# A change to a kernel

A Trainium2 kernel in raw Bass. Each change is traced through the code before it is run; then its result is given, and at the end why.

## The inputs

From the reference program:

~~~python
kernel_name = 'mk_adaln_d2_jaxref_r4_6d753e'
~~~

The reference program's inputs, by name, type and shape:

~~~text
L0_attn_X: float32 [2, 2048, 256]
L0_attn_W_q: float32 [256, 256]
L0_attn_W_k: float32 [256, 256]
L0_attn_W_v: float32 [256, 256]
L0_attn_W_o: float32 [256, 256]
L0_ffn_gate_w: float32 [8, 256]
L0_ffn_expert_w: float32 [8, 256, 256]
L0_c: float32 [2, 256]
L0_wmod: float32 [256, 1536]
L1_attn_key: float32 [512, 4, 256]
L1_attn_value: float32 [512, 4, 256]
L1_attn_u_w: float32 [512, 256]
L1_attn_u_b: float32 [512]
L1_attn_v_w: float32 [512, 256]
L1_attn_v_b: float32 [512]
L1_attn_o_w: float32 [256, 512]
L1_attn_o_b: float32 [256]
L1_attn_pos: float32 [8, 511]
L1_attn_zero: float32 [8, 1]
L1_attn_neg: float32 [8, 511]
L1_ffn_ln_w: float32 [256]
L1_ffn_Wg: float32 [256, 8]
L1_ffn_bg: float32 [8]
L1_ffn_W1a: float32 [8, 256, 1024]
L1_ffn_b1a: float32 [8, 1024]
L1_ffn_W1b: float32 [8, 256, 1024]
L1_ffn_b1b: float32 [8, 1024]
L1_ffn_W2: float32 [8, 1024, 256]
L1_ffn_b2: float32 [8, 256]
L1_c: float32 [2, 256]
L1_wmod: float32 [256, 1536]
~~~

## The kernel

This version passes the check below. Parts that the changes do not touch are left out, as marked.

~~~python
from contextlib import ExitStack
import numpy as np
import concourse.bass as bass
from concourse import mybir
F32 = mybir.dt.float32
BF16 = mybir.dt.bfloat16
I32 = mybir.dt.int32
U32 = mybir.dt.uint32
F32R = mybir.dt.float32r
ACT = mybir.ActivationFunctionType
ALU = mybir.AluOpType
AX = mybir.AxisListType
B, T, D = 2, 2048, 256
NTOK = B * T
P = 128
KT = D // P
CH = 512
TPC = CH // P
NCH = NTOK // CH
CPS = T // CH
NT = NTOK // P
# ... lines 22 to 37 left out
ST = 512
SPT = ST // P
HT = ST // 2
# ... lines 41 to 43 left out
SIZES = [ST, ST, HT, ST, ST, HT, ST, HT] * 3
NTILES = len(SIZES)
# ... lines 46 to 55 stand in the diff
class Count:
    def __init__(self, engine, sem, start=0):
        self.engine, self.sem, self.start, self.n = engine, sem, start, 0
    def add(self, instruction):
        instruction.then_inc(self.sem, 1)
        self.n += 1
    def wait(self):
        self.engine.wait_ge(self.sem, self.start + self.n)
    def step(self, instruction):
        self.add(instruction)
        self.wait()
# ... lines 67 to 70 left out
class Mem:
    of_stage, cleared = [], []
    def __init__(self, nc, stack):
        self.nc, self.stack = nc, stack
    def sb(self, name, shape, dt=F32):
        return self.stack.enter_context(self.nc.sbuf_tensor(name, shape, dt))
    def ps(self, name, shape, dt=F32):
        return self.stack.enter_context(self.nc.psum_tensor(name, shape, dt))
    def sem(self, name):
        taken = self.nc.alloc_semaphore(name)
        Mem.of_stage.append(taken)
        return taken
SA, CA, GA, SB_, CB, GB = range(6)
def guard_gates(nc, mods, own, sign, mag):
    for which in (GA, GB):
# ... lines 86 to 88 left out
        own.step(nc.vector.scalar_tensor_tensor(out=mag, in0=gate, scalar=-1.0, in1=gate,
                                                op0=ALU.mult, op1=ALU.max))
        own.step(nc.vector.tensor_scalar(mag, mag, 0.25, None, ALU.max))
        own.step(nc.vector.scalar_tensor_tensor(out=gate, in0=sign, scalar=-1.0, in1=mag,
                                                op0=ALU.add, op1=ALU.mult))
# ... lines 94 to 102 left out
    own.step(nc.vector.scalar_tensor_tensor(out=spread, in0=spread, scalar=0.25, in1=spread, op0=ALU.mult, op1=ALU.mult))
# ... lines 104 to 111 left out
    own.step(nc.vector.scalar_tensor_tensor(out=k.spread[:, :], in0=k.spread[:, :], scalar=0.25, in1=k.spread[:, :],
                                            op0=ALU.mult, op1=ALU.mult))
# ... lines 114 to 130 left out
def load_scores_rows(engine, k, s, qa, ka, loaded, groups=range(len(Q_PARTS))):
    for g in groups:
        qp, kp = Q_PARTS[g], K_PARTS[g]
        for dst, qk, part in ((qa, 0, qp), (ka, 1, kp)):
# ... lines 135 to 148 left out
        last = nc.tensor.matmul(out[:, hh, 0:width], qa[0:QROWS, hd, q0:q0 + P], ka[0:QROWS, hd, bank * CH:bank * CH + width],
                                start=True, stop=bank < c)
# ... lines 151 to 198 left out
        def rows_of(i):
            return slice(i * TPC, (i + 1) * TPC)
# ... lines 201 to 245 left out
                def add(i, qk):
                    pool.wait_ge(qk_taken, 4 * i + 2 * qk + 2)
                    if not first(i):
                        pool.wait_ge(last_part, 2 * i + qk - 1)
                    nc.gpsimd.tensor_tensor(rem[:, qk, :, :], rot[:, qk, 0, :, :], rot[:, qk, 1, :, :],
                                            ALU.add).then_inc(rot_ready, 1)
# ... lines 252 to 479 left out
def attention(nc, a, k):
    with ExitStack() as stack:
# ... lines 482 to 505 left out
        ones_set, own, recip_ready = m.sem("ones_set"), m.sem("b_own"), m.sem("recip_ready")
# ... lines 507 to 514 stand in the diff
        LOADS = 2 * len(Q_PARTS) + 1
# ... lines 516 to 604 left out
        with nc.Block(no_gpsimd_drain=True) as block:
            @block.gpsimd
            def _(pool):
# ... lines 608 to 612 left out
                def mask(s, n):
                    c, j = units[n]
                    lo = (j - TPC * c) * P
                    for h in range(HG):
                        pool.wait_ge(probs_ready, HG * (UNITS * s + n) + h + 1)
                        block_ = probs[:, (UNITS * s + n) % NPROBS, h, lo:lo + P]
                        last = nc.gpsimd.affine_select(block_, block_, pattern=[[1, P]], compare_op=ALU.is_ge, fill=0.0, base=0,
                                                       channel_multiplier=-1)
# ... lines 621 to 627 stand in the diff
                        if diag_no[n] == 2 * TPC - 1:
                            if s == 0:
                                pool.wait_ge(diag_masked, 2 * TPC)
                                for n1 in range(1, NBUF):
                                    nc.gpsimd.memset(ka[n1][QROWS:QROWS + SPLIT, :, :], 1.0).then_inc(ones_set, 1)
# ... lines 633 to 636 left out
            def _(sp):
                def place(s, buf, c):
                    n = CPS * s + c
                    sp.wait_ge(max_rows_ready, n + 1)
                    for o in range(SPLIT):
# ... lines 642 to 648 stand in the diff
                            clear_slots(at(PER_STAGE * (s - 1) + n // 3, CLEAR, CLEAR))
# ... lines 650 to 659 stand in the diff
            @block.tensor
            def _(pe):
                def maximum(s, buf, u, at_bank):
                    maximum_products(nc, k, qa[buf], ka[buf], u, p_m[:, at_bank, :, :]).then_inc(k.max_scores, 1)
                def scores(s, buf, n, h, more):
                    c, j = units[n]
                    lo = max(0, j - TPC * c) * P
# ... lines 667 to 671 left out
                def values(s, buf, n):
                    c, j = units[n]
                    lo = max(0, j - TPC * c) * P
# ... lines 675 to 856 left out
        gated = m.sb("o_gated", [P, TPC, D])
# ... lines 858 to 860 left out
        x_loaded = [m.sem(f"o_x_loaded{n}") for n in range(2)]
# ... lines 862 to 867 left out
        def rows_of(i):
            return slice(i * TPC, (i + 1) * TPC)
        with nc.Block() as block:
            @block.sync
            def _(sp):
                def load(i):
                    sp.dma_start(xin[:, i % 2, :, :],
                                 a["x"][i * CH:(i + 1) * CH, :].rearrange("(u p) d -> p u d", p=P)).then_inc(x_loaded[i % 2], 16)
                sp.dma_start(w[:, :, :], a["woT"].rearrange("(k p) n -> p k n", p=P)).then_inc(w_loaded, 16)
                load(0)
                load(1)
                sp.dma_start(ew.cT[:, :, :], a["cT1"]).then_inc(c_loaded, 16)
                sp.dma_start(ew.raw_gate[:, :, :], a["gateT"].rearrange("(k p) n -> p k n", p=P)).then_inc(e_loaded, 16)
                sp.dma_start(ew.iota[:, :], a["iota8"]).then_inc(e_loaded, 16)
                sp.dma_start(ew.raw[:, :, :], a["expertT"].rearrange("(k p) n -> p k n", p=P)).then_inc(e_loaded, 16)
                sp.dma_start(ew.wm[:, :, :], a["wmod1"].rearrange("(k p) n -> p k n", p=P)).then_inc(e_loaded, 16)
                clear_last_stage(sp)
                for i in range(2, NCH):
                    sp.wait_ge(x1_ready, i - 1)
                    load(i)
                sp.wait_ge(e_loaded, 16 * E_LOADS)
            @block.gpsimd
            def _(pool):
                pool.wait_ge(e_high, 1)
                nc.gpsimd.tensor_tensor(ew.gate[:, LO, :, :], ew.raw_gate[:, :, :], ew.gate[:, HI, :, :],
                                        ALU.subtract).then_inc(e_ready, 1)
                for bank in range(BANKS):
                    pool.wait_ge(e_high, bank + 2)
                    nc.gpsimd.tensor_tensor(ew.bank(ew.w[:, LO, :, :], bank), ew.bank(ew.raw, bank), ew.bank(ew.w[:, HI, :, :], bank),
                                            ALU.subtract).then_inc(e_ready, 1)
                pool.wait_ge(e_ready, 1 + BANKS)
# ... lines 899 to 949 left out
            def _(dve):
                nc.vector.memset(ew.ones[:, :], 1.0).then_inc(ones_set, 1)
                dve.wait_ge(ones_set, 1)
                dve.wait_ge(c_ready, 1)
                for kt in range(KT):
                    for b in range(B):
                        nc.vector.tensor_scalar(ew.cb[:, kt, b, :], ew.ones[:, :], ew.silu_c[:, kt, b:b + 1], None, ALU.mult
                                                ).then_inc(cb_ready, 1)
                for i in range(NCH):
                    dve.wait_ge(product, i + 1)
                    nc.vector.tensor_tensor(gated[:, :, :], p_o[:, i % 2, :, :], k.mod(0, i // CPS, GA),
                                            ALU.mult).then_inc(scaled, 1)
                    dve.wait_ge(x_loaded[i % 2], 16 * (i // 2 + 1))
                    dve.wait_ge(scaled, i + 1)
                    nc.vector.tensor_tensor(k.x[:, rows_of(i), :], gated[:, :, :], xin[:, i % 2, :, :], ALU.add).then_inc(x1_ready, 1)
                    dve.wait_ge(x1_ready, i + 1)
                    row_stats(nc, k, i)
def top1_experts(nc, a, k, ew):
    EPB = E0 // BANKS
    HALF = E0 // 2
    with ExitStack() as stack:
# ... lines 971 to 985 left out
        paired, half_ready, summed = m.sem("c_paired"), m.sem("c_half_ready"), m.sem("c_summed")
        own = m.sem("c_own")
# ... lines 988 to 998 left out
        with nc.Block() as block:
            @block.sync
            def _(sp):
                clear_last_stage(sp)
# ... lines 1003 to 1097 left out
            def _(dve):
# ... lines 1099 to 1144 left out
                aggregate(nc, Count(dve, own), k).then_inc(k.ve_ready, 1)
# ... lines 1146 to 1151 left out
                dve.wait_ge(mod_copied, len(halves))
# ... lines 1153 to 1159 stand in the diff
        wo = m.sb("w_o1", [P, FB1, D])
# ... lines 1161 to 1166 left out
        token_no = table[:, 2 * NTILES + 3 * E1:2 * NTILES + 3 * E1 + NT]
# ... lines 1168 to 1177 left out
        xn_all, row_ids = xn_rows[:, :, 0:D], xn_rows[:, :, D:SW]
# ... lines 1179 to 1184 left out
        best = m.sb("r_best", [P, 2, CPS, PAIR])
        same, rest = m.sb("r_same", [P, PAIR, E1]), m.sb("r_rest", [P, PAIR, E1])
        first_at, slot = m.sb("r_first_at", [P, PAIR]), m.sb("r_slot", [P, PAIR])
# ... lines 1188 to 1195 stand in the diff
        base = m.sb("r_base", [P, 2, E1])
        lone_from, lone_lin = m.sb("r_lone_from", [P, 1]), m.sb("r_lone_lin", [P, NTILES])
# ... lines 1198 to 1216 left out
        y_built, g_ready, product, taken, x3_ready = (m.sem("d_" + n) for n in ("y_built", "g_ready", "product", "taken", "x3_ready"))
        ve_ready, rstd_ready = m.sem("l_ve_ready"), m.sem("l_rstd_ready")
        n_ready, n_squared, n_ms, n_rms = m.sem("l_n_ready"), m.sem("l_n_squared"), m.sem("l_n_ms"), m.sem("l_n_rms")
# ... lines 1220 to 1226 stand in the diff
        LAST = CPS - 1
# ... lines 1228 to 1235 left out
        def rows_of(j):
            i = (j % B) * CPS + j // B
            return slice(i * TPC, (i + 1) * TPC)
        def row(tile, j, u):
# ... lines 1240 to 1242 left out
        with nc.Block(no_gpsimd_drain=True) as block:
            @block.sync
            def _(sp):
                sp.dma_start(ob_all[:, :], a["o_b"].partition_broadcast(P)).then_inc(small_loaded, 16)
                sp.dma_start(w[:, :, :], a["w_uv"].rearrange("(k p) n -> p k n", p=P)).then_inc(w_loaded, 16)
                sp.dma_start(bias[:, :], a["b_uv"]).then_inc(w_loaded, 16)
                sp.dma_start(toep[:, :, :], a["toep"]).then_inc(w_loaded, 16)
                sp.dma_start(wo[:, :, :], a["o_wT"].rearrange("(f p) n -> p f n", p=P)).then_inc(w_loaded, 16)
                sp.dma_start(ln_all[:, :], a["ln_w"].partition_broadcast(P)).then_inc(small_loaded, 16)
                sp.dma_start(w_l[:, :, :], a["Wg"].rearrange("(k p) n -> p k n", p=P)).then_inc(small_loaded, 16)
                sp.dma_start(b_l[:, :], a["bg"].partition_broadcast(P)).then_inc(small_loaded, 16)
                for dst, src in ((iota, "iota8"), (later, "before"), (ones, "ones"), (table, "tile_table")):
                    sp.dma_start(dst[:, :], a[src]).then_inc(route_loaded, 16)
                clear_last_stage(sp)
# ... lines 1257 to 1262 stand in the diff
                    pool.wait_ge(h_ms, j + 1)
                    nc.gpsimd.tensor_tensor(rms[:, 0, j % 2, :], ms[:, 0, j % 2, :], half[:, :], ALU.pow).then_inc(h_rms, 1)
                def bias_rows(j):
# ... lines 1266 to 1268 left out
                    rows = h[:, j // B % 2, j % B, :, :]
                    nc.gpsimd.tensor_tensor(rows, rows, ob_all[:, :].unsqueeze(1).to_broadcast([P, TPC, D]), ALU.add).then_inc(biased, 1)
                def deviation(j):
                    pool.wait_ge(ve_ready, j + 1)
                    nc.gpsimd.tensor_tensor(k.rstd[:, rows_of(j)], k.ve[:, rows_of(j)], k.neghalf[:, 0:TPC], ALU.pow).then_inc(rstd_ready, 1)
                def inverse_root(j):
                    pool.wait_ge(n_ms, j + 1)
                    nc.gpsimd.tensor_tensor(rms[:, 1, j % 2, :], ms[:, 1, j % 2, :], k.neghalf[:, 0:TPC], ALU.pow).then_inc(n_rms, 1)
                def scatter(g, lo, hi):
                    c, n0, n1 = groups[g]
                    size = (n1 - n0) * TPC
                    for s in range(lo, hi):
# ... lines 1281 to 1283 left out
                        pool.indirect_dma_start(out=k.x_slots[:, :],
                                                out_offset=bass.IndirectOffsetOnAxis(ap=k.slots[:, q, t:t + 1], axis=0),
                                                in_=xn_rows[:, t, :], in_offset=None).then_inc(scattered, 16)
                pool.wait_ge(ve_all, 1)
                nc.gpsimd.tensor_tensor(k.rstd[:, :], k.ve[:, :], k.neghalf[:, :], ALU.pow).then_inc(rstd_all, 1)
# ... lines 1289 to 1324 left out
            def _(act):
# ... lines 1326 to 1409 left out
                square_n(2 * LAST + 1)
# ... lines 1411 to 1418 stand in the diff
                    if which == 1:
                        pe.wait_ge(xn_ready, TPC * (j + 1))
                    else:
                        pe.wait_ge(weighed, j + 1)
# ... lines 1423 to 1508 left out
            def _(dve):
                c_own = Count(dve, own)
                def tt(out, x, y, op):
                    c_own.step(nc.vector.tensor_tensor(out, x, y, op))
                def ts(out, x, s1, s2, op1, op2=None):
                    if op2 is None:
                        c_own.step(nc.vector.tensor_scalar(out, x, s1, None, op1))
                    else:
                        c_own.step(nc.vector.tensor_scalar(out, x, s1, s2, op1, op2))
# ... lines 1518 to 1545 left out
                def weigh(j):
                    if j == 0:
                        dve.wait_ge(small_loaded, 16 * SMALL_LOADS)
                    dve.wait_ge(gn_ready, TPC * (j + 1))
                    rows = xn_all[:, rows_of(j), :]
                    nc.vector.tensor_tensor(rows, rows, ln_all[:, :].unsqueeze(1).to_broadcast([P, TPC, D]),
                                            ALU.mult).then_inc(weighed, 1)
# ... lines 1553 to 1600 left out
                def take_logits(j):
                    dve.wait_ge(logit_psum, j + 1 if j >= 2 * LAST else B * (j // B + 1))
                    nc.vector.tensor_tensor(logits[:, j // B % 2, j % B * TPC:(j % B + 1) * TPC, :], p_logits(j),
                                            b_l[:, :].unsqueeze(1).to_broadcast([P, TPC, E1]), ALU.add).then_inc(logits_taken, 1)
                def choose(g):
                    c, n0, n1 = groups[g]
                    size, lo, hi = (n1 - n0) * TPC, n0 * TPC, n1 * TPC
# ... lines 1608 to 1610 left out
                    dve.wait_ge(logits_taken, B * c + n1)
                    iota_all = iota[:, :].unsqueeze(1).to_broadcast([P, size, E1])
                    for q in range(2):
# ... lines 1614 to 1624 left out
                        if q == 0:
                            c_own.step(nc.vector.scalar_tensor_tensor(out=rest[:, 0:size, :], in0=onehot[:, 0, 0:size, :], scalar=MASKED,
# ... lines 1627 to 1632 stand in the diff
                    tt(cum[:, (g + 1) % 2, :], cum[:, g % 2, :], some[:, :], ALU.add)
                def place(g):
                    c, n0, n1 = groups[g]
# ... lines 1636 to 1640 left out
                    for q in range(2):
                        tt(same[:, 0:size, :], onehot[:, q, 0:size, :], run[:, 0:size, :], ALU.mult)
                        c_own.step(nc.vector.tensor_reduce(out=slot[:, 0:size], in_=same[:, 0:size, :], op=ALU.add, axis=AX.X))
# ... lines 1644 to 1657 stand in the diff
# ... lines 1658 to 1664 left out
                c_own.wait()
# ... lines 1666 to 1708 left out
                weigh(2 * LAST + 1)
# ... lines 1710 to 1719 stand in the diff
                ts(nhalf[:, :], count[:, :], float(HT - 1), None, ALU.add)
# ... lines 1721 to 1755 left out
                tt(owns[:, 0, :, :], owns[:, 0, :, :], owns[:, 1, :, :], ALU.add)
                tt(owns[:, 0, :, :], owns[:, 0, :, :], region_no.unsqueeze(1).to_broadcast([P, NTILES, E1]), ALU.mult)
# ... lines 1758 to 1764 stand in the diff
        NHID = LAG + 1
# ... lines 1766 to 1769 left out
# ... lines 1770 to 1777 stand in the diff
# ... lines 1778 to 1782 left out
        x_loaded = m.sem("f_x_loaded")
# ... lines 1784 to 1788 left out
# ... lines 1789 to 1801 stand in the diff
# ... lines 1802 to 1807 left out
        def last_tile(t):
            return t == NTILES - 1
        with nc.Block(no_gpsimd_drain=True) as block:
            @block.sync
            def _(sp):
# ... lines 1813 to 1831 left out
                def load(t):
# ... lines 1833 to 1839 stand in the diff
# ... lines 1840 to 1853 left out
                    if t >= 2:
                        sp.wait_ge(y_ready, t - 1)
# ... lines 1856 to 1916 left out
            def _(act):
                def round_x(t):
                    act.wait_ge(turned, t + 1)
                    nc.scalar.activation(xT[:, t % 2, HI, :, 0:SIZES[t]], p_t[:, :, 0:SIZES[t]], ACT.Copy).then_inc(xT_high, 1)
                def round_weights(t, q):
# ... lines 1922 to 1929 left out
                    else:
                        if n == 0:
                            act.wait_ge(w2_loaded[par], 16 * (t // 2 + 1))
# ... lines 1933 to 1938 stand in the diff
                for t in range(NTILES):
                    size, par = SIZES[t], t % 2
                    act.wait_ge(b_loaded[par], 16 * 2 * (t // 2 + 1))
                    for f in range(FB):
# ... lines 1943 to 1951 left out
# ... lines 1952 to 1957 stand in the diff
                            round_weights(t + 1, f - AHEAD_AT)
            @block.vector
            def _(dve):
                def rest_of_x(t):
                    size = SIZES[t]
                    dve.wait_ge(xT_high, t + 1)
                    nc.vector.tensor_tensor(xT[:, t % 2, LO, :, 0:size], p_t[:, :, 0:size], xT[:, t % 2, HI, :, 0:size],
                                            ALU.subtract).then_inc(xT_ready, 1)
# ... lines 1966 to 1985 stand in the diff
                                            ALU.subtract).then_inc(w2_ready, 1)
                def hide(t, f):
# ... lines 1988 to 1995 left out
# ... lines 1996 to 2037 stand in the diff
                            pool.wait_ge(w_high, PIECES * t + q + 1)
                            nc.gpsimd.tensor_tensor(piece_part(q, LO), piece_raw(q, t % 2), piece_part(q, HI),
# ... lines 2040 to 2089 stand in the diff
        self.identb = m.sb("identb", [P, P], BF16)
        self.masks = m.sb("masks", [P, P], BF16)
        self.mods = [None, m.sb("mods1", [P, B, 6, D])]
        self.stats = m.sb("stats", [P, NT, 6])
        self.mean, self.ve, self.rstd = m.sb("mean", [P, NT]), m.sb("ve", [P, NT]), m.sb("rstd", [P, NT])
# ... lines 2095 to 2106 stand in the diff
        def dram(name, shape, dt=F32):
# ... lines 2108 to 2114 stand in the diff
        return self.mods[layer][:, at(b, 1, 1), which, :].to_broadcast([P, TPC, D])
    def mod1(self, layer, b, which):
        return self.mods[layer][:, at(b, 1, 1), which, :].rearrange("p o d -> p (o d)")
def end_stage(nc):
    for sem in Mem.cleared:
        nc.release_semaphore(sem)
    Mem.of_stage, Mem.cleared = [], Mem.of_stage
def clear_last_stage(sp):
    for sem in Mem.cleared:
        sp.sem_clear(sem)
def program(nc, a, out):
    Mem.cleared = []
    with ExitStack() as stack:
        m = Mem(nc, stack)
        k = Kept(nc, m)
        Mem.of_stage = []
        with ExitStack() as block0:
# ... lines 2132 to 2141 left out
            with ExitStack() as both:
                ew = ExpertWeights(nc, Mem(nc, both))
                output_projection(nc, a, k, ew)
# ... lines 2145 to 2155 stand in the diff
    a = {"x": g["L0_attn_X"].reshape(NTOK, D)}
# ... lines 2157 to 2178 left out
    for size in SIZES:
        lin.append(2 * whole if size == ST else 2 * WHOLE + lone)
# ... lines 2181 to 2188 stand in the diff
    a["trig"] = np.stack([np.tile(np.cos(angle), (P // DH, 1)), np.tile(sign * np.sin(angle), (P // DH, 1))], axis=1)
# ... lines 2190 to 2192 left out
def kernel(**inputs):
    import concourse.bacc as bacc
    from concourse.bass_utils import run_bass_kernel_spmd
    nc = bacc.Bacc("TRN2", target_bir_lowering=False, num_devices=1)
# ... lines 2197 to 2203 stand in the diff
~~~

## The check

Each version is built for the chip and then run in the instruction-level simulator with its race detector on. The run must end, and the outputs must be finite and agree with the reference within bounds. A version can fail by a data race, a semaphore race, a deadlock, NaN or inf, wrong values, a read of memory that it has not written, or a refusal by the build. The simulator fills memory that was never written with NaN and refuses most reads of bytes that still belong to an earlier tile.

## Change 1, to the kernel above

~~~diff
--- before.py
+++ after.py
@@ -46,10 +46,10 @@
 assert SIZES.count(ST) == WHOLE and SIZES.count(HT) == LONE
 REGION = NTOK + ST
 NSLOT = E1 * REGION + ST
-SW = D + 2
+SW = D + 3
+TOKEN, FIRST, GAP = D, D + 1, D + 2
 CLEAR = TPC * P
-SECOND = NTOK + SPT
-YROWS = SECOND + NTOK + 1
+OUT_ROWS = NTOK + CLEAR
 PAIR = B * TPC
 HI, LO = 0, 1
 PRODUCTS = ((HI, HI), (HI, LO), (LO, HI))
@@ -507,8 +507,8 @@
         IDLE = (NS - 1 + 1) % NBUF
         sign, mag = (qa[IDLE][:, n, 0:2 * B * D].bitcast(F32).rearrange("p (b d) -> p b d", b=B) for n in range(2))
         gates_own = m.sem("b_gates_own")
-        slot_zeros = k.mods[1][:, :, :, :].rearrange("p b s d -> p (b s d)")[:, 0:CLEAR // P * SW]
-        slot_zeros_set, slots_cleared = m.sem("slot_zeros_set"), m.sem("slots_cleared")
+        slot_empty = k.mods[1][:, :, :, :].rearrange("p b s d -> p (b s d)")[:, 0:CLEAR // P * SW]
+        slot_empty_loaded, slots_cleared = m.sem("slot_empty_loaded"), m.sem("slots_cleared")
         CLEARS = NSLOT // CLEAR
         PER_STAGE = CLEARS // (NS - 2)
         assert NSLOT % CLEAR == 0 and CLEARS - PER_STAGE * (NS - 2) == 1 and 3 * PER_STAGE <= UNITS
@@ -621,7 +621,6 @@
                     last.then_inc(diag_masked, 1)
                 for s in range(1, NBUF):
                     load(s)
-                nc.gpsimd.memset(slot_zeros, 0.0).then_inc(slot_zeros_set, 1)
                 for s in range(NS):
                     for n in diag_no:
                         mask(s, n)
@@ -642,7 +641,7 @@
                         sp.dma_start(qa[buf][QROWS + o:QROWS + o + 1, :, c * CH:(c + 1) * CH],
                                      max_rows[o * HG:(o + 1) * HG, c % 2, :]).then_inc(max_placed[c % 2], 16)
                 def clear_slots(rows):
-                    sp.dma_start(k.x_slots[rows, :].rearrange("(p u) d -> p (u d)", p=P), slot_zeros).then_inc(slots_cleared, 16)
+                    sp.dma_start(k.x_slots[rows, :].rearrange("(p u) d -> p (u d)", p=P), slot_empty).then_inc(slots_cleared, 16)
                 def stage(s, buf, more, loads):
                     for n in range(UNITS):
                         if more and not first(s) and n % 3 == 0 and n // 3 < PER_STAGE:
@@ -650,10 +649,11 @@
                         turned = maxima_turned_at(s, n, more)
                         if turned:
                             place(turned[0], (buf + TURN_MAXIMA[n][1]) % NBUF, turned[1])
+                sp.dma_start(slot_empty, a["empty_slots"]).then_inc(slot_empty_loaded, 16)
                 clear_last_stage(sp)
                 for c in range(2):
                     place(0, 0, c)
-                sp.wait_ge(slot_zeros_set, 1)
+                sp.wait_ge(slot_empty_loaded, 16)
                 clear_slots(slice((CLEARS - 1) * CLEAR, CLEARS * CLEAR))
                 all_stages(sp, stage)
                 sp.wait_ge(slots_cleared, 16 * CLEARS)
@@ -1153,7 +1153,7 @@
                 for which in (CA, CB):
                     nc.vector.tensor_scalar(k.mods[1][:, :, which, :], k.mods[1][:, :, which, :], 1.0, None, ALU.add).then_inc(mods_ready, 1)
                 finish(NT - 1, 1)
-def layer1(nc, a, k):
+def layer1(nc, a, k, out):
     with ExitStack() as stack:
         m = Mem(nc, stack)
         w = m.sb("w_uv", [P, KT, 2 * F1])
@@ -1188,8 +1188,6 @@
         onehot, chosen = m.sb("r_onehot", [P, 2, PAIR, E1]), m.sb("r_chosen", [P, 2, PAIR, E1])
         some, cum = m.sb("r_some", [P, E1]), m.sb("r_cum", [P, 2, E1])
         run = m.sb("r_run", [P, PAIR, E1])
-        gap, weight_sum = m.sb("r_gap", [P, CPS, PAIR]), m.sb("r_weight_sum", [P, CPS, PAIR])
-        pair_weights = m.sb("r_pair_weights", [P, 2, CPS, PAIR])
         count_i, half_i = m.sb("r_count_i", [P, E1], I32), m.sb("r_half_i", [P, E1], I32)
         count, nhalf, both = m.sb("r_count", [P, E1]), m.sb("r_nhalf", [P, E1]), m.sb("r_both", [P, 2, E1])
         ends, start = m.sb("r_ends", [P, 2, 2, E1]), m.sb("r_start", [P, 2, E1])
@@ -1220,7 +1218,7 @@
         gn_ready, weighed = m.sem("l_gn_ready"), m.sem("l_weighed")
         logit_psum, logits_taken = m.sem("l_logit_psum"), m.sem("l_logits_taken")
         chosen_ready, counted, ranked, slots_ready = (m.sem("r_" + n) for n in ("chosen_ready", "counted", "ranked", "slots_ready"))
-        total_ready, gap_ready, exp_ready = m.sem("r_total_ready"), m.sem("r_gap_ready"), m.sem("r_exp_ready")
+        total_ready = m.sem("r_total_ready")
         scattered = k.scattered
         W_LOADS, SMALL_LOADS, ROUTE_LOADS = 4, 4, 4
         NB = 2 * B * FB1
@@ -1257,6 +1255,11 @@
                 sp.wait_ge(w_loaded, 16 * W_LOADS)
                 sp.wait_ge(small_loaded, 16 * SMALL_LOADS)
                 sp.wait_ge(route_loaded, 16 * ROUTE_LOADS)
+                for j in range(NCH):
+                    sp.wait_ge(x3_ready, j + 1)
+                    rows = rows_of(j)
+                    sp.dma_start(out[rows.start * P:rows.stop * P, :].rearrange("(u p) d -> p u d", p=P), k.x[:, rows, :]
+                                 ).then_inc(k.x3_stored, 16)
             @block.gpsimd
             def _(pool):
                 def root_mean_square(j):
@@ -1411,8 +1414,6 @@
                 copy(2, 2 * LAST)
                 scale_n(2 * LAST + 1)
                 copy(2, 2 * LAST + 1)
-                act.wait_ge(gap_ready, 1)
-                nc.scalar.activation(pair_weights[:, 1, :, :], gap[:, :, :], ACT.Exp).then_inc(exp_ready, 1)
             @block.tensor
             def _(pe):
                 def turn(which, j):
@@ -1627,6 +1628,9 @@
                                                                       in1=logits[:, c % 2, lo:hi, :], op0=ALU.mult, op1=ALU.add))
                     nc.vector.tensor_tensor(chosen[:, g % 2, 0:size, :], onehot[:, 0, 0:size, :], onehot[:, 1, 0:size, :],
                                             ALU.add).then_inc(chosen_ready, 1)
+                    gaps = row_ids[:, :, GAP - D].rearrange("p (n c u) -> p n c u", n=B, c=CPS)[:, n0:n1, c, :]
+                    best_of = [best[:, q, c, lo:hi].rearrange("p (n u) -> p n u", n=n1 - n0) for q in range(2)]
+                    c_own.add(nc.vector.tensor_tensor(gaps, best_of[1], best_of[0], ALU.subtract))
                     dve.wait_ge(chosen_ready, g + 1)
                     c_own.step(nc.vector.tensor_reduce(out=some[:, :], in_=chosen[:, g % 2, 0:size, :].rearrange("p t e -> p e t"),
                                                        op=ALU.add, axis=AX.X))
@@ -1644,14 +1648,6 @@
                         dst = k.slots[:, q, :].rearrange("p (n c u) -> p n c u", n=B, c=CPS)[:, n0:n1, c, :]
                         nc.vector.tensor_copy(dst, slot[:, 0:size].rearrange("p (n u) -> p n u", n=n1 - n0)).then_inc(slots_ready, 1)
                         dve.wait_ge(slots_ready, 2 * g + q + 1)
-                def token_weights():
-                    ts(weight_sum[:, :, :], pair_weights[:, 1, :, :], 1.0, None, ALU.add)
-                    c_own.step(nc.vector.reciprocal(pair_weights[:, 0, :, :], weight_sum[:, :, :]))
-                    tt(pair_weights[:, 1, :, :], pair_weights[:, 1, :, :], pair_weights[:, 0, :, :], ALU.mult)
-                    for q in range(2):
-                        for n in range(B):
-                            dst = k.weights[:, q, :].rearrange("p (n c u) -> p n c u", n=B, c=CPS)[:, n, :, :]
-                            c_own.add(nc.vector.tensor_copy(dst, pair_weights[:, q, :, n * TPC:(n + 1) * TPC]))
                 aggregate(nc, c_own, k).then_inc(ve_all, 1)
                 c_own.add(nc.vector.memset(cum[:, :, :], 0.0))
                 dve.wait_ge(rstd_all, 1)
@@ -1710,10 +1706,6 @@
                 place(LAST)
                 take_logits(2 * LAST + 1)
                 choose(LAST + 1)
-                c_own.wait()
-                nc.vector.tensor_tensor(gap[:, :, :], best[:, 1, :, :], best[:, 0, :, :], ALU.subtract).then_inc(gap_ready, 1)
-                dve.wait_ge(exp_ready, 1)
-                token_weights()
                 place(LAST + 1)
                 dve.wait_ge(total_ready, 1)
                 c_own.step(nc.vector.tensor_copy(count[:, :], p_total))
@@ -1758,7 +1750,7 @@
                 c_own.step(nc.vector.tensor_reduce(out=used[:, 1, :], in_=owns[:, 0, :, :], op=ALU.add, axis=AX.X))
                 c_own.step(nc.vector.tensor_copy(k.owners[:, :], used[:, 1, :]))
                 ts(k.owner_ids[:, :], used[:, 1, :], 1.0, None, ALU.add)
-def routed_experts(nc, a, k):
+def routed_experts(nc, a, k, out):
     with ExitStack() as stack:
         m = Mem(nc, stack)
         LAG = 2
@@ -1770,8 +1762,11 @@
         b1 = m.sb("f_b1", [P, 2, 2 * FB])
         b2 = m.sb("f_b2", [P, 2, D])
         x = m.sb("f_x", [P, SPT, SW])
-        second, dump = m.sb("f_second", [P, SPT]), m.sb("f_dump", [P, SPT])
-        dump_no = m.sb("f_dump_no", [P, SPT])
+        euler, gap_exp = m.sb("f_euler", [P, SPT]), m.sb("f_gap_exp", [P, SPT])
+        chosen_exp, exp_sum = m.sb("f_chosen_exp", [P, SPT]), m.sb("f_exp_sum", [P, SPT])
+        weight = m.sb("f_weight", [P, SPT])
+        batch_weight = m.sb("f_batch_weight", [P, 2, B, SPT])
+        y_gate = m.sb("f_y_gate", [P, SPT, D])
         y_to = m.sb("f_y_to", [P, 3, SPT], U32)
         xT = m.sb("f_xT", [P, 2, 2, KT, ST], F32R)
         gate = m.sb("f_gate", [P, 2, ST])
@@ -1789,13 +1784,17 @@
         gate_ready, hidden_raw = m.sem("f_gate_ready"), m.sem("f_hidden_raw")
         hidden_high, hidden_ready = m.sem("f_hidden_high"), m.sem("f_hidden_ready")
         y_ready, y_stored = m.sem("f_y_ready"), k.y_stored
-        second_ready, y_to_ready, dump_set = m.sem("f_second_ready"), m.sem("f_y_to_ready"), m.sem("f_dump_set")
+        euler_set, gap_exp_ready, weight_own = m.sem("f_euler_set"), m.sem("f_gap_exp_ready"), m.sem("f_weight_own")
+        y_to_ready, weights_ready = m.sem("f_y_to_ready"), m.sem("f_weights_ready")
+        half_gated, gate_ready_y, y_biased = m.sem("f_half_gated"), m.sem("f_gate_ready_y"), m.sem("f_y_biased")
         blocks_to = [sum(SIZES[:t]) // P for t in range(NTILES + 1)]
         pieces = [(1, 0), (2, 0), (1, 1), (1, 2), (1, 3), (2, 1)]
         PIECES, AHEAD = len(pieces), 3
         F1P, F2P = 2, FB // 2
         PIECES1, PIECES2 = FB // F1P, FB // F2P
         TURN_AT, AHEAD_AT = 3, FB - AHEAD
+        WEIGHTS_AT, GATE_AT = 4, 4
+        WEIGHT_OWN = 5
         def piece(q, one, two):
             which, n = pieces[q]
             if which == 1:
@@ -1833,7 +1832,7 @@
                     size, par = SIZES[t], t % 2
                     if t:
                         sp.wait_ge(turned, t)
-                        sp.wait_ge(y_to_ready, t)
+                        sp.wait_ge(weights_ready, t)
                     row = sp.value_load(k.rows[0:1, t:t + 1], min_val=0, max_val=NSLOT - ST)
                     sp.dma_start(x[:, 0:size // P, :], k.x_slots[bass.ds(row, size), :].rearrange("(u p) d -> p u d", p=P)
                                  ).then_inc(x_loaded, 16)
@@ -1933,6 +1932,13 @@
                         if t:
                             act.wait_ge(down_psum, FB * (t - 1) + (n + 1) * F2P)
                     nc.scalar.activation(piece_part(q, HI), piece_raw(q, par), ACT.Copy).then_inc(w_high, 1)
+                def half_gate_of_y(t):
+                    act.wait_ge(weights_ready, t + 1)
+                    if t:
+                        act.wait_ge(y_ready, t)
+                    for u in range(SIZES[t] // P):
+                        nc.scalar.activation(y_gate[:, u, :], k.mods[1][:, 0, GB, :], ACT.Copy,
+                                             scale=batch_weight[:, t % 2, 0, u:u + 1]).then_inc(half_gated, 1)
                 round_x(0)
                 for q in range(AHEAD):
                     round_weights(0, q)
@@ -1952,6 +1958,8 @@
                         nc.scalar.activation(hidden[:, (n - 1) % NHID, HI, 0:size], gate[:, f % 2, 0:size], ACT.Copy).then_inc(hidden_high, 1)
                         if f == TURN_AT and not last_tile(t):
                             round_x(t + 1)
+                        if f == TURN_AT:
+                            half_gate_of_y(t)
                         if f < PIECES - AHEAD:
                             round_weights(t, AHEAD + f)
                         if f >= AHEAD_AT and not last_tile(t):
@@ -1966,20 +1974,36 @@
                 def find_rows(t):
                     blocks = SIZES[t] // P
                     dve.wait_ge(x_loaded, 16 * t + 16)
-                    nc.vector.tensor_scalar(second[:, 0:blocks], x[:, 0:blocks, D + 1], k.owner_ids[:, t:t + 1], float(SECOND),
-                                            ALU.not_equal, ALU.mult).then_inc(second_ready, 1)
-                    nc.vector.scalar_tensor_tensor(out=dump[:, 0:blocks], in0=x[:, 0:blocks, D], scalar=0.0, in1=dump_no[:, 0:blocks],
-                                                   op0=ALU.is_equal, op1=ALU.mult).then_inc(second_ready, 1)
-                    dve.wait_ge(second_ready, 4 * t + 2)
-                    nc.vector.tensor_tensor(dump[:, 0:blocks], dump[:, 0:blocks], x[:, 0:blocks, D], ALU.add
-                                            ).then_inc(second_ready, 1)
-                    dve.wait_ge(second_ready, 4 * t + 3)
-                    nc.vector.tensor_tensor(second[:, 0:blocks], second[:, 0:blocks], dump[:, 0:blocks], ALU.add
-                                            ).then_inc(second_ready, 1)
-                    dve.wait_ge(second_ready, 4 * t + 4)
                     if t >= 3:
                         dve.wait_ge(y_stored, 16 * blocks_to[t - 2])
-                    nc.vector.tensor_copy(y_to[:, t % 3, 0:blocks], second[:, 0:blocks]).then_inc(y_to_ready, 1)
+                    nc.vector.tensor_copy(y_to[:, t % 3, 0:blocks], x[:, 0:blocks, TOKEN]).then_inc(y_to_ready, 1)
+                def weigh(t):
+                    blocks = SIZES[t] // P
+                    c = Count(dve, weight_own, WEIGHT_OWN * t)
+                    token, chosen_first, owner = x[:, 0:blocks, TOKEN], x[:, 0:blocks, FIRST], k.owner_ids[:, t:t + 1]
+                    exps, chosen, total, w = (b[:, 0:blocks] for b in (gap_exp, chosen_exp, exp_sum, weight))
+                    dve.wait_ge(gap_exp_ready, t + 1)
+                    c.add(nc.vector.scalar_tensor_tensor(out=chosen, in0=chosen_first, scalar=owner, in1=exps,
+                                                         op0=ALU.not_equal, op1=ALU.mult))
+                    c.step(nc.vector.tensor_scalar(total, exps, 1.0, None, ALU.add))
+                    c.add(nc.vector.scalar_tensor_tensor(out=chosen, in0=chosen_first, scalar=owner, in1=chosen,
+                                                         op0=ALU.is_equal, op1=ALU.add))
+                    c.step(nc.vector.reciprocal(total, total))
+                    c.step(nc.vector.tensor_tensor(w, chosen, total, ALU.mult))
+                    for b, side in enumerate((ALU.is_lt, ALU.is_ge)):
+                        last = nc.vector.scalar_tensor_tensor(out=batch_weight[:, t % 2, b, 0:blocks], in0=token, scalar=float(T), in1=w,
+                                                              op0=side, op1=ALU.mult)
+                    last.then_inc(weights_ready, 1)
+                    assert c.n == WEIGHT_OWN
+                def gate_of_y(t):
+                    blocks = SIZES[t] // P
+                    dve.wait_ge(weights_ready, t + 1)
+                    for u in range(blocks):
+                        dve.wait_ge(half_gated, blocks_to[t] + u + 1)
+                        last = nc.vector.scalar_tensor_tensor(out=y_gate[:, u, :], in0=k.mods[1][:, 1, GB, :],
+                                                              scalar=batch_weight[:, t % 2, 1, u:u + 1], in1=y_gate[:, u, :],
+                                                              op0=ALU.mult, op1=ALU.add)
+                    last.then_inc(gate_ready_y, 1)
                 def rest_of_w2(t, q):
                     dve.wait_ge(w_high, PIECES * t + q + 1)
                     nc.vector.tensor_tensor(piece_part(q, LO), piece_raw(q, t % 2), piece_part(q, HI),
@@ -1996,42 +2020,62 @@
                     nc.vector.tensor_tensor(hidden[:, (n - 1) % NHID, LO, 0:size], gate[:, f % 2, 0:size],
                                             hidden[:, (n - 1) % NHID, HI, 0:size],
                                             ALU.subtract).then_inc(hidden_ready, 1)
+                    if f == LAG - 1 and t:
+                        weigh_y(t - 1)
                 def take_y(t):
                     blocks = SIZES[t] // P
                     dve.wait_ge(down_psum, FB * t + FB)
                     if t:
                         dve.wait_ge(y_stored, 16 * blocks_to[t])
                     nc.vector.tensor_tensor(y[:, 0:blocks, :], p_y[:, 0:blocks, :],
-                                            b2[:, t % 2, :].unsqueeze(1).to_broadcast([P, blocks, D]), ALU.add).then_inc(y_ready, 1)
+                                            b2[:, t % 2, :].unsqueeze(1).to_broadcast([P, blocks, D]), ALU.add).then_inc(y_biased, 1)
+                def weigh_y(t):
+                    blocks = SIZES[t] // P
+                    dve.wait_ge(y_biased, t + 1)
+                    dve.wait_ge(gate_ready_y, t + 1)
+                    nc.vector.tensor_tensor(y[:, 0:blocks, :], y[:, 0:blocks, :], y_gate[:, 0:blocks, :], ALU.mult).then_inc(y_ready, 1)
                 rest_of_x(0)
                 dve.wait_ge(w_high, 1)
                 nc.vector.tensor_tensor(piece_part(0, LO), piece_raw(0, 0), piece_part(0, HI), ALU.subtract).then_inc(w1_first_ready, 1)
                 rest_of_w2(0, 1)
-                for u in range(SPT):
-                    last = nc.vector.memset(dump_no[:, u:u + 1], float(-u))
-                last.then_inc(dump_set, 1)
-                dve.wait_ge(dump_set, 1)
                 find_rows(0)
+                weigh(0)
                 for t in range(NTILES):
                     for f in range(FB):
                         hide(t, f)
                         if f == TURN_AT and not last_tile(t):
                             rest_of_x(t + 1)
                             find_rows(t + 1)
+                        if f == GATE_AT:
+                            gate_of_y(t)
+                        if f == WEIGHTS_AT and not last_tile(t):
+                            weigh(t + 1)
                         if f < PIECES - AHEAD and pieces[AHEAD + f][0] == 2:
                             rest_of_w2(t, AHEAD + f)
                         if f >= AHEAD_AT and not last_tile(t) and pieces[f - AHEAD_AT][0] == 2:
                             rest_of_w2(t + 1, f - AHEAD_AT)
                 take_y(NTILES - 1)
+                weigh_y(NTILES - 1)
             @block.gpsimd
             def _(pool):
                 def scatter(t):
                     pool.wait_ge(y_to_ready, t + 1)
                     pool.wait_ge(y_ready, t + 1)
                     for u in range(SIZES[t] // P):
-                        pool.indirect_dma_start(out=k.y_rows[:, :],
+                        pool.indirect_dma_start(out=out[:, :],
                                                 out_offset=bass.IndirectOffsetOnAxis(ap=y_to[:, t % 3, u:u + 1], axis=0),
-                                                in_=y[:, u, :], in_offset=None).then_inc(y_stored, 16)
+                                                in_=y[:, u, :], in_offset=None, compute_op=ALU.add).then_inc(y_stored, 16)
+                def gap_exponential(t):
+                    blocks = SIZES[t] // P
+                    pool.wait_ge(x_loaded, 16 * t + 16)
+                    if t:
+                        pool.wait_ge(weights_ready, t)
+                    nc.gpsimd.tensor_tensor(gap_exp[:, 0:blocks], euler[:, 0:blocks], x[:, 0:blocks, GAP], ALU.pow
+                                            ).then_inc(gap_exp_ready, 1)
+                nc.gpsimd.memset(euler[:, :], float(np.e)).then_inc(euler_set, 1)
+                pool.wait_ge(euler_set, 1)
+                gap_exponential(0)
+                pool.wait_ge(k.x3_stored, 16 * NCH)
                 for t in range(NTILES):
                     for q, (which, n) in enumerate(pieces):
                         if which == 1 and (t, n) != (0, 0):
@@ -2040,50 +2084,10 @@
                                                     ALU.subtract).then_inc(w1_ready, 1)
                     if t:
                         scatter(t - 1)
+                    if not last_tile(t):
+                        gap_exponential(t + 1)
                 scatter(NTILES - 1)
                 pool.wait_ge(y_stored, 16 * blocks_to[NTILES])
-def combine(nc, a, k, out):
-    with ExitStack() as stack:
-        m = Mem(nc, stack)
-        ys = m.sb("g_ys", [P, 2, NT, D])
-        res = m.sb("g_res", [P, NT, D])
-        loaded, stored = [m.sem(f"g_loaded{i}") for i in range(NCH)], m.sem("g_stored")
-        weighed, summed, gated, done = (m.sem("g_" + n) for n in ("weighed", "summed", "gated", "done"))
-        def rows_of(i):
-            return slice(i * TPC, (i + 1) * TPC)
-        with nc.Block() as block:
-            @block.sync
-            def _(sp):
-                for i in range(NCH):
-                    for q in range(2):
-                        row = q * SECOND + 1 + i * CH
-                        sp.dma_start(ys[:, q, rows_of(i), :], k.y_rows[row:row + CH, :].rearrange("(u p) d -> p u d", p=P)
-                                     ).then_inc(loaded[i], 16)
-                clear_last_stage(sp)
-                for i in range(NCH):
-                    sp.wait_ge(done, i + 1)
-                    sp.dma_start(out[i * CH:(i + 1) * CH, :].rearrange("(u p) d -> p u d", p=P), res[:, rows_of(i), :]
-                                 ).then_inc(stored, 16)
-                sp.wait_ge(stored, 16 * NCH)
-            @block.scalar
-            def _(act):
-                for i in range(NCH):
-                    act.wait_ge(loaded[i], 16 * 2)
-                    for t in range(i * TPC, (i + 1) * TPC):
-                        nc.scalar.activation(res[:, t, :], ys[:, 0, t, :], ACT.Copy, scale=k.weights[:, 0, t:t + 1]
-                                             ).then_inc(weighed, 1)
-            @block.vector
-            def _(dve):
-                for i in range(NCH):
-                    rows = res[:, rows_of(i), :]
-                    for t in range(i * TPC, (i + 1) * TPC):
-                        dve.wait_ge(weighed, t + 1)
-                        nc.vector.scalar_tensor_tensor(out=res[:, t, :], in0=ys[:, 1, t, :], scalar=k.weights[:, 1, t:t + 1],
-                                                       in1=res[:, t, :], op0=ALU.mult, op1=ALU.add).then_inc(summed, 1)
-                    dve.wait_ge(summed, (i + 1) * TPC)
-                    nc.vector.tensor_tensor(rows, rows, k.mod(1, i // CPS, GB), ALU.mult).then_inc(gated, 1)
-                    dve.wait_ge(gated, i + 1)
-                    nc.vector.tensor_tensor(rows, rows, k.x[:, rows_of(i), :], ALU.add).then_inc(done, 1)
 class Kept:
     def __init__(self, nc, m):
         self.ident = m.sb("ident", [P, P])
@@ -2095,12 +2099,11 @@
         self.spread, self.neghalf = m.sb("spread", [P, NT]), m.sb("neghalf", [P, NT])
         self.x = m.sb("x", [P, NT, D])
         self.stage0_loaded, self.mods_taken = m.sem("stage0_loaded"), m.sem("mods_taken")
-        self.y_stored, self.scattered = m.sem("y_stored"), m.sem("x_scattered")
+        self.y_stored, self.scattered, self.x3_stored = m.sem("y_stored"), m.sem("x_scattered"), m.sem("x3_stored")
         self.stage_loaded = [m.sem(f"stage_loaded{n}") for n in range(NBUF)]
         self.power_set, self.ve_ready, self.rstd_ready = m.sem("power_set"), m.sem("ve_ready"), m.sem("rstd_ready")
         self.max_scores, self.max_taken = m.sem("max_scores"), m.sem("max_taken")
         self.scaled, self.x2_ready = m.sem("c_scaled"), m.sem("c_x2_ready")
-        self.weights = m.sb("weights", [P, 2, NT])
         self.slots = m.sb("slots", [P, 2, NT], U32)
         self.owners, self.rows = m.sb("owners", [P, NTILES], I32), m.sb("rows", [P, NTILES], I32)
         self.owner_ids = m.sb("owner_ids", [P, NTILES])
@@ -2108,7 +2111,7 @@
             return nc.dram_tensor(name, shape, dt, kind="Internal").ap()
         self.qk_rows = dram("qk_scr", [2 * SPLIT * B * D, T], BF16)
         self.v_scr = dram("v_scr", [NS, P, JT, HG * VW])
-        self.x_slots, self.y_rows = dram("x_slots", [NSLOT, SW]), dram("y_rows", [YROWS, D])
+        self.x_slots = dram("x_slots", [NSLOT, SW])
         self.qk_scr = {(qk, part): self.qk_rows[(qk * SPLIT + part) * B * D:(qk * SPLIT + part + 1) * B * D, :]
                        for qk in range(2) for part in range(SPLIT)}
     def mod(self, layer, b, which):
@@ -2145,11 +2148,9 @@
                 end_stage(nc)
                 top1_experts(nc, a, k, ew)
                 end_stage(nc)
-        layer1(nc, a, k)
+        layer1(nc, a, k, out)
         end_stage(nc)
-        routed_experts(nc, a, k)
-        end_stage(nc)
-        combine(nc, a, k, out)
+        routed_experts(nc, a, k, out)
 def lay_out(inputs):
     g = {n: np.asarray(v) for n, v in inputs.items()}
     swap = np.arange(D) ^ 1
@@ -2181,8 +2182,11 @@
         whole, lone = whole + (size == ST), lone + (size == HT)
     experts = np.arange(E1)
     table = np.concatenate([lin, np.multiply(lin, HT), experts * REGION, experts, experts])
-    token_no = np.arange(P)[:, None] + np.arange(NT) * P + 1
+    token_no = np.arange(P)[:, None] + np.arange(NT) * P
     a["tile_table"] = np.concatenate([np.tile(table, (P, 1)), token_no], axis=1).astype(np.float32)
+    empty = np.zeros((P, TPC, SW), np.float32)
+    empty[:, :, TOKEN] = NTOK + np.arange(CLEAR).reshape(P, TPC)
+    a["empty_slots"] = empty.reshape(P, TPC * SW)
     theta = np.power(np.float32(10000.0), np.float32(-2.0) * np.arange(DH // 2, dtype=np.float32) / np.float32(DH))
     angle = (np.arange(T, dtype=np.float32)[:, None] * theta[None, :]).T.repeat(2, axis=0)
     sign = np.where(np.arange(DH) % 2 == 0, -1, 1).astype(np.float32)[:, None]
@@ -2197,7 +2201,7 @@
     arrays = lay_out(inputs)
     a = {n: nc.dram_tensor(f"in_{n}", v.shape, mybir.dt.from_np(v.dtype), kind="ExternalInput").ap()
          for n, v in arrays.items()}
-    out = nc.dram_tensor("out", [NTOK, D], F32, kind="ExternalOutput").ap()
+    out = nc.dram_tensor("out", [OUT_ROWS, D], F32, kind="ExternalOutput").ap()
     program(nc, a, out)
     r = run_bass_kernel_spmd(nc, [{f"in_{n}": v for n, v in arrays.items()}], core_ids=[0])
-    return r.results[0]["out"].reshape(B, T, D)
+    return r.results[0]["out"][0:NTOK].reshape(B, T, D)
~~~

### Trace

1. Hunks in order.
   - `SW` becomes 259 (`TOKEN` 256, `FIRST` 257, `GAP` 258). `YROWS` goes; `OUT_ROWS` = 4096+512 = 4608.
   - Attention: `slot_zeros` memset becomes `slot_empty`, loaded by DMA under `slot_empty_loaded`.
   - layer1: the softmax weights are removed, the score gap goes into column `GAP`, and SP stores `k.x` to `out` under `k.x3_stored`.
   - routed_experts: adds `gap_exp`, `batch_weight`, `y_gate`, `weigh`, `gate_of_y`, `weigh_y`; the scatter goes to `out` with `compute_op=ALU.add`.
   - `combine`, `y_rows` and `k.weights` are removed.
   - Host: `token_no` loses its +1, `empty_slots` is added, and the result is sliced `[0:NTOK]`.

2. Is `slot_empty` filled before use? Its width is 4·259 = 1036 floats, and `mods1` holds 2·6·256 = 3072. The host array is `[P, TPC * SW]`, which matches. SP issues the load, then waits `slot_empty_loaded` 16 before the first `clear_slots`. No second DMA uses that semaphore. Closed.

3. Which index does an empty slot carry? `empty[:, :, TOKEN] = NTOK + np.arange(CLEAR).reshape(P, TPC)`, and the clear maps chunk row p·4+u to 4096+p·4+u, so the values run 4096..4607. Any 512 consecutive slots carry distinct values, even a tile starting at offset 256. The largest, 4607, lies inside `out`. There is no duplicate index inside one DMA and no out-of-bounds index.

4. layer1 `gaps`: `row_ids[:, :, GAP - D]` is [P,32], viewed as [P,nn,4]; `best_of` splits size into the same shape. The write is `c_own.add`, and the following `c_own.step` waits the total count, so it finishes before `place(g)` releases slots. The lines writing `best` are left out, as are those writing `TOKEN` and `FIRST`; the max must precede the one-hot that depends on it. No printed line breaks this.

5. x3 store: j=0 gives rows 0..3, so out rows 0..511; j=1 gives i=4, so rows 2048..2559; j=7 gives i=7, so rows 3584..4095. The eight stores cover 0..4095 exactly. `k.x3_stored` belongs to `Kept`, so no stage clears it. Pool waits `16 * NCH` = 128, the full total, before any scatter. The base values of the tokens are therefore landed.

6. Do accumulates of one token meet? The Trainium skill's DMA page warns that an accumulating DMA reads its destination and writes it later, with nothing holding the bytes between. A token has two slots with different experts, so different tiles. `scatter(t)` waits `y_ready` t+1, which comes from `weigh_y(t)`. That waits `y_biased` t+1, from `take_y(t)`, which waits `y_stored` ≥ 16·blocks_to[t], the full count of all previous scatters. For t=1 that is 64; for t=2, 128. Each tile's read-modify-write starts after all earlier ones landed. Within a tile the rows are distinct. Closed for owned tiles. The row address of an unowned tile is computed in left-out lines; whether it could repeat real rows cannot be read here.

7. `weigh(t)`: add, step, add, step, step gives 5 = `WEIGHT_OWN`; each later start is 5t. For first choice, chosen = 0+1; for second, exps·1+0; dividing by 1+exps gives the two softmax weights. Token < 2048 goes to batch 0, otherwise 1, which agrees with the zero-based `token_no`. `gap_exp` is rewritten only after `weights_ready` t. `x` is reloaded after `turned` and `weights_ready` t; `weigh` waited on Pool's read, and `find_rows` sits earlier in the DVE's FIFO. Closed.

8. Gate tile: ACT `half_gate_of_y(t)` waits `weights_ready` t+1 and `y_ready` t, so the old `y_gate` was consumed by `weigh_y(t-1)`. DVE waits each `half_gated` count. For t=0, f=4: counts 1..4. `batch_weight` has two slots; tile t+1 overwrites t−1's, after `gate_of_y(t-1)`. The [P,1] scale and scalar operands are legal forms.

9. Is there a cycle? FB follows from the four w1 pieces of two: 8, and `AHEAD_AT` = 5. In tile t, DVE at f=1 runs `weigh_y(t-1)`, whose gate was made at f=4 of t−1. Pool finishes tile t's pieces once ACT rounds them by f=2, then scatters t−1, then makes `gap_exponential(t+1)`; DVE needs that at f=4, after `find_rows(t+1)` at f=3. SP's load t+1 needs `weights_ready` t+1, given in tile t−1. The call of `take_y` is in left-out lines of `hide`; if it precedes the end of f=1, there is no cycle. At the last tile, `take_y` and `weigh_y` run in line.

10. What does the add read at rows 4096..4607? The scatter now uses `out=out[:, :]` with `compute_op=ALU.add`, which reads its destination. Step 5's stores end at row 4095. No other printed line writes `out`. Do empty slots always reach a scatter? The tiles cover 15·512 + 9·256 = 9984 slots, against 8192 token placements, so at least 1792 lanes carry values ≥ 4096 on any routing. The former plain write to a dump row read nothing; this one reads bytes that no instruction wrote.

11. Does the slice close it? `r.results[0]["out"][0:NTOK]` drops the rows after the run, so token values are untouched. The read still occurs during the run, where never-written memory is NaN, so NaN + y would be stored. Only an initially zeroed output buffer would hide it, and no printed line provides that.

12. Space: `y_gate` adds 4 KiB per partition and the small tiles little; the total cannot be formed here. `combine`'s large buffers go.

13. Weighing: ordering, indices and counts hold on printed lines, with unowned tiles left open. The unwritten dump rows are read on every schedule by the first tile holding an empty slot. The forecast is a read of memory never written, with doubt over how the output buffer starts.

Verdict before the run: it reads memory that it has not written, or goes out of bounds (chance of passing: 39 in 100).

### Result

The version passed the check. It also gave the right result on a Trainium2 chip.

## Why change 1 passed

A near version failed with a data race:

~~~text
RaceCondition: Single-core race (core 0)
WRITE(f_x) without proper synchronization with prior op READ(f_x) which is DVE instruction #2103, but this WRITE is only synchronized with DVE instructions through #2102. The current op is SDMA packets on HWDGE queue of SP (qSPDynamicHW) engines 0,1,2,3,4,5,6,7,8,9,10,11,12,13,14,15 (#311 on engine 0).
[cut]
~~~

From that version to this one:

~~~diff
--- before.py
+++ after.py
@@ -1786,5 +1786,5 @@
         y_ready, y_stored = m.sem("f_y_ready"), k.y_stored
         euler_set, gap_exp_ready, weight_own = m.sem("f_euler_set"), m.sem("f_gap_exp_ready"), m.sem("f_weight_own")
-        y_to_ready, weights_ready, x_free = m.sem("f_y_to_ready"), m.sem("f_weights_ready"), m.sem("f_x_free")
+        y_to_ready, weights_ready = m.sem("f_y_to_ready"), m.sem("f_weights_ready")
         half_gated, gate_ready_y, y_biased = m.sem("f_half_gated"), m.sem("f_gate_ready_y"), m.sem("f_y_biased")
         blocks_to = [sum(SIZES[:t]) // P for t in range(NTILES + 1)]
@@ -1833,5 +1833,5 @@
                     if t:
                         sp.wait_ge(turned, t)
-                        sp.wait_ge(x_free, t)
+                        sp.wait_ge(weights_ready, t)
                     row = sp.value_load(k.rows[0:1, t:t + 1], min_val=0, max_val=NSLOT - ST)
                     sp.dma_start(x[:, 0:size // P, :], k.x_slots[bass.ds(row, size), :].rearrange("(u p) d -> p u d", p=P)
@@ -1934,5 +1934,5 @@
                     nc.scalar.activation(piece_part(q, HI), piece_raw(q, par), ACT.Copy).then_inc(w_high, 1)
                 def half_gate_of_y(t):
-                    act.wait_ge(x_free, t + 1)
+                    act.wait_ge(weights_ready, t + 1)
                     if t:
                         act.wait_ge(y_ready, t)
@@ -1993,5 +1993,6 @@
                     for b, side in enumerate((ALU.is_lt, ALU.is_ge)):
                         last = nc.vector.scalar_tensor_tensor(out=batch_weight[:, t % 2, b, 0:blocks], in0=token, scalar=float(T), in1=w,
-                                                              op0=side, op1=ALU.mult).then_inc(weights_ready if b else x_free, 1)
+                                                              op0=side, op1=ALU.mult)
+                    last.then_inc(weights_ready, 1)
                     assert c.n == WEIGHT_OWN
                 def gate_of_y(t):
~~~

The easiest break is the single-buffered `x`. SP's `load(t)` overwrites it, so the load must wait until `weigh` has read columns `TOKEN` and `FIRST` and Pool's `gap_exponential` has read `GAP`. In `weigh`, both passes of `for b, side in enumerate((ALU.is_lt, ALU.is_ge))` read `in0=token`, a slice of `x`. So the release must ride on the second: `last.then_inc(weights_ready, 1)`, met by `sp.wait_ge(weights_ready, t)`.

The near version put `x_free` on the pass with b = 0 and made SP wait for that. The pass with b = 1 was still reading when the reload could start. Its message fits: the `f_x` write is synchronized "through #2102", while DVE #2103 reads. Likely #2102 is the `is_lt` pass and #2103 the `is_ge` pass. The deciding rule, from message and code, is that a release covers DVE instructions only through the one carrying the increment. That the near version would corrupt data on a chip is not run.

Repeated adds into one token row are kept apart by `dve.wait_ge(y_stored, 16 * blocks_to[t])`, as the DMA page requires. `pool.wait_ge(k.x3_stored, 16 * NCH)` lands the base values first. Rows from `NTOK` up are dropped by `[0:NTOK]`.

The trace in hindsight. Steps 10, 11 and 13 went wrong. Step 10 is right that no printed line writes rows 4096..4607 before `compute_op=ALU.add` reads them. Step 11 then assumed, unchecked, that the output buffer starts as NaN and that this read fails the check. The run refutes that failure; whether the buffer starts filled or the DMA's add is not checked, no output shows. What the code did show: real tokens index below `NTOK`, empty slots at or above it, and `[0:NTOK]` discards the latter, so no token value depends on them. Step 11 saw this slice and overruled it.

Step 10's "on any routing" also claims too much, since step 6 had left the address of unowned tiles open; 9984 − 8192 = 1792 counts lanes only.

Step 7 closed the `x` reload correctly with `weights_ready`, but never said that both `batch_weight` passes read `token`, the exact point the near version breaks. The orderings of steps 5, 6 and 8 recount correctly.

To carry over. When a single buffer is reloaded by DMA, find on each engine the last instruction that reads any column of it and check that the release increment sits on that one, on a later compute instruction of the same engine, or behind a wait or an explicit drain that covers it, not merely on an earlier pass of the same loop. When padding lanes add into spare output rows, check whether those rows can reach the compared result before forecasting a failure from them.
